# A change to a kernel

A Trainium2 kernel in raw Bass. Each change is traced through the code before it is run; then its result is given, and at the end why.

## The inputs

From the reference program:

~~~python
kernel_name = 'mk_decoder_preln_d1_seqx_r4_1e4f9d'
~~~

The reference program's inputs, by name, type and shape:

~~~text
x: float32 [2, 512, 1024]
ctx_4096: float32 [2, 1024, 1024]
L0_attn_q_codes: int32 [1024, 4096]
L0_attn_q_scales: float32 [8, 4096]
L0_attn_k_codes: int32 [1024, 1024]
L0_attn_k_scales: float32 [8, 1024]
L0_attn_v_codes: int32 [1024, 1024]
L0_attn_v_scales: float32 [8, 1024]
L0_attn_o_codes: int32 [4096, 1024]
L0_attn_o_scales: float32 [32, 1024]
L0_xattn_x1_scale: float32 [1]
L0_xattn_x1_zp: float32 [1]
L0_xattn_x2_scale: float32 [1]
L0_xattn_x2_zp: float32 [1]
L0_ffn_weight: float32 [1024, 1024]
~~~

## The kernel

This version passes the check below. Parts that the changes do not touch are left out, as marked.

~~~python
from contextlib import ExitStack
import numpy as np
import concourse.bass as bass
from concourse import mybir
ALU = mybir.AluOpType
ACT = mybir.ActivationFunctionType
AX_X = mybir.AxisListType.X
F32 = mybir.dt.float32
F16 = mybir.dt.float16
BF16 = mybir.dt.bfloat16
I32 = mybir.dt.int32
P = 128
B, S, D = 2, 512, 1024
NH, NKV, HD, GS = 32, 8, 128, 128
RF = NH // NKV
TT = B * S // P
TB = S // P
KB = D // P
CTX = 1024
NB = D // S
# ... lines 21 to 38 left out
KV_STREAM = 4 * 8
SLOTS = B * RF
N_SLOTS = NKV * SLOTS
# ... lines 42 to 44 left out
NEXT_FROM = SLOTS // 2
# ... lines 46 to 69 left out
CB = D // P
UNITS = CB // B
O_LAG = 3
V_SLOTS = [(0, 2, 2, 4, 6), (6, 6, 7, 9, 11), (11, 11, 12, 14, 16)]
O_BACK = UNITS * O_LAG
N_UNITS = NH * CB
RING = 2
# ... lines 77 to 81 left out
WF_FROM = (NKV - WF_PAIRS + 1) * SLOTS
# ... lines 83 to 98 left out
LATE_UNITS = range(2, UNITS)
# ... lines 100 to 105 left out
def q_index(g, i):
    if isinstance(g, int) and g == 0 and i < NEXT_FROM:
        return STREAM_FIRST + i
    return g * (2 * SLOTS) + (STREAM_FIRST + 2 * i + 1)
def o_index(g, i):
    if isinstance(g, int) and g == 0 and i < NEXT_FROM:
        return STREAM_FIRST + NEXT_FROM + i
    if isinstance(g, int) and g == NKV - 1 and i >= NEXT_FROM:
        return g * (2 * SLOTS) + STREAM_FIRST + NEXT_FROM + i
    return g * (2 * SLOTS) + (STREAM_FIRST + 2 * i)
# ... lines 116 to 123 left out
TURN_BLOCKS = 3 * TURN_STEP + TB
# ... lines 125 to 128 left out
def build(nc, x_in, ctx_in, codes, scales, q_scales, q_scalars, ffn_w, rope_cos, rope_sin, ident_in, mask_in, out):
    with ExitStack() as ctx:
# ... lines 131 to 156 left out
        stats = sb("stats", [P, LN_AT_ONCE, NB, 6], F32)
# ... lines 158 to 175 left out
        o_table = work16[:, ao_w + 2 * TURN_W:ao_w + 2 * TURN_W + 2 * N_SLOTS * UNITS].bitcast(F32).rearrange(
            "p (s c) -> p s c", c=UNITS)
# ... lines 178 to 230 left out
        def x1_rows(t, h=None):
            c0, c1 = (0, CB) if h is None else (h * UNITS, (h + 1) * UNITS)
# ... lines 233 to 238 left out
        def h_bank(t):
            return score_ps if t < TB and t % 2 else side_ps
# ... lines 241 to 248 left out
        def col_ps(b, h):
            return [q_ps, score_ps[:, 0, :], score_ps[:, 1, :], q_ps][b * NB + h]
# ... lines 251 to 299 left out
        q_summed = sem("q_summed")
# ... lines 301 to 304 left out
        exp_done = sem("exp_done")
# ... lines 306 to 324 left out
        col_summed = sem("col_summed")
        cc_ready = sem("cc_ready")
# ... lines 327 to 375 left out
        def unit_of(i, k):
            h, b = divmod(i, B)
            return h + b, (0 if b else UNITS) + k
# ... lines 379 to 388 left out
        def ctx_half(g, i):
            q = (g - 1) * SLOTS + i
# ... lines 391 to 394 left out
        def _(sp):
# ... lines 396 to 452 left out
            def next_pieces(g, i):
                p = g * SLOTS + i
                after = (g, i + 1) if i + 1 < SLOTS else (g + 1, 0)
# ... lines 456 to 458 left out
                if not (known(p) and p + 1 >= N_SLOTS):
# ... lines 460 to 486 left out
            def body(g, with_ctx=False):
                for i in range(SLOTS):
                    p = g * SLOTS + i
# ... lines 490 to 498 left out
                    if known(p) and p == N_SLOTS - 1:
                        sp.wait_ge(q_done, N_SLOTS)
# ... lines 501 to 532 left out
        def _(pe):
# ... lines 534 to 537 left out
            def k_group(m, kb):
                n, head, b = m * KB + kb, m % NKV, m // NKV
                if kb == 0:
                    pe.wait_ge(h_ready, 2 * TB * (b + 1))
# ... lines 542 to 551 left out
                for l in range(2):
                    mm = pe.matmul(k_bank(n), k_codes(head, kb), hT[:, l, kb, b * S:(b + 1) * S],
                                   start=l == 0, stop=l == 1)
                mm.then_inc(k_done, 1)
            def v_group(i, kb):
# ... lines 557 to 562 left out
                mm = three_products(proj_ps[:, i % 2, :], lambda l: hT[:, l, kb, j * P:(j + 1) * P],
                                    lambda l: v_weights[c][:, l, kb * PIECE:(kb + 1) * PIECE], kb == 0, kb == KB - 1)
                if kb == KB - 1:
                    mm.then_inc(v_done, 1)
            def turn_h(t):
                pe.wait_ge(norm_ready, t + 1)
                if t >= 2:
                    pe.wait_ge(h_ready, 2 * t - 2 if t <= TB else 2 * t)
                for u in range(2):
                    for k in range(4):
                        mm = pe.transpose(h_bank(t)[:, u, k * P:(k + 1) * P],
                                          hn[:, t % 4, (4 * u + k) * P:(4 * u + k + 1) * P], ident[:, :])
                    mm.then_inc(h_turned, 1)
            def turn_k_rows():
                pe.wait_ge(k_rows_landed, 16)
                for c in range(KB // 2):
                    mm = pe.transpose(out_ps[:, 0, c * KV_STREAM:(c + 1) * KV_STREAM], k_rows[:, c * P:(c + 1) * P],
                                      ident[0:KV_STREAM, 0:KV_STREAM])
                mm.then_inc(k_rows_turned, 1)
            def turn_scales():
                pe.wait_ge(scale_rows_landed, 16)
                pe.wait_ge(h_ready, 2 * TT)
                for c in range(UNITS):
                    mm = pe.transpose(pv_ps[:, c * P:(c + 1) * P], scale_rows[:, c * P:(c + 1) * P], ident[:, :])
                mm.then_inc(scale_rows_turned, 1)
            def q_part(g, i, kbs):
                h, b = divmod(i, B)
                p = g * SLOTS + i
                if kbs[0] == 0:
                    pe.wait_ge(piece_done, g * SLOTS + (2 * h + 2))
# ... lines 593 to 596 left out
                    elif known(p) and p <= FIRST_PIECES:
                        pe.wait_ge(q_summed, (1, 1, 3)[p - 2])
                    else:
                        pe.wait_ge(q_summed, p)
                for kb in kbs:
                    mm = three_products(q_bank(p), lambda l: w_a[:, l, (h % RING * KB + kb) * P:(h % RING * KB + kb + 1) * P],
                                        lambda l: hT[:, l, kb, b * S:(b + 1) * S], kb == 0, kb == KB - 1)
                if kbs[-1] == KB - 1:
                    mm.then_inc(q_done, 1)
# ... lines 606 to 608 left out
            for t in range(1, TB):
# ... lines 610 to 612 left out
            for t in range(3):
                for kb in range(KB):
                    v_group(t, kb)
                turn_h(TB + t)
# ... lines 617 to 635 left out
            def scores(p, i, g, u):
# ... lines 637 to 645 left out
                if not (known(p) and 3 * p + u < 2):
                    pe.wait_ge(exp_done, p * 3 + (u - 1))
                for qb, off in SCORE_UNITS[u]:
# ... lines 649 to 654 left out
                    mm = pe.matmul(o, q[1], k[0], start=False, stop=True)
                mm.then_inc(s_done[u], 1)
            def weigh(p, i, g):
# ... lines 658 to 663 left out
                order = [(0, 0, 0), (0, 0, 1)] + [(kb, l, m) for kb in range(1, TB) for l, m in ((0, 0), (0, 1), (1, 0))]
                for kb, l, m in order + [(0, 1, 0)]:
                    at = kb + kb * TURN_STEP
                    mm = pe.matmul(pv_ps[:, kb * P:S],
                                   v_sb[:, bass.ds(g, 1), l, b * TB + kb, :].rearrange("p a d -> p (a d)"),
                                   probT[:, m, at:kb + (TB - 1) * TURN_STEP + 1:TURN_STEP, :],
                                   start=(kb, l, m) == (0, 0, 0), stop=(kb, l, m) == (0, 1, 0))
                mm.then_inc(pv_done, 1)
            def o_unit(p, i, k):
# ... lines 673 to 678 left out
                if known(p) and p == O_LAG and k < 2:
                    pe.wait_ge(*((v_ready, V_TILES), (q_summed, FIRST_PIECES))[k])
                else:
                    pe.wait_ge(o_added, p * UNITS + (k - O_BACK - 1))
                for b in range(B):
                    for l in range(2):
                        mm = pe.matmul(o[:, b, :], o_codes[:, h % RING, cb * P:(cb + 1) * P],
                                       ao[:, h % 2, l, b * S:(b + 1) * S], start=l == 0, stop=l == 1)
                mm.then_inc(o_done, 1)
            def slot(g, i):
                p = g * SLOTS + i
                prev = (g, i - 1) if i else (g - 1, SLOTS - 1)
                ahead = (g, i + Q_AHEAD) if i < SLOTS - Q_AHEAD else (g + 1, i + Q_AHEAD - SLOTS)
                has_prev = not (known(p) and p == 0)
                has_ahead = not (known(p) and p >= N_SLOTS - Q_AHEAD)
                has_o = not (known(p) and p < O_LAG)
                if known(p) and p == N_SLOTS - 1:
                    scores(p, i, g, 0)
                    o_unit(p - 1, prev[1], 3)
                    scores(p, i, g, 1)
                    o_unit(p, i, 0)
                    o_unit(p, i, 1)
                    scores(p, i, g, 2)
                    column_sums(0, 0)
                    o_unit(p, i, 2)
                    o_unit(p, i, 3)
                    weigh(p - 1, prev[1], prev[0])
                    o_unit(N_SLOTS, 0, 0)
                    o_unit(N_SLOTS, 0, 1)
                    return
                v_at = V_SLOTS[p] if known(p) and p < O_LAG else None
                if v_at:
                    v_blocks(v_at[0], v_at[1])
                scores(p, i, g, 0)
                if v_at:
                    v_blocks(v_at[1], v_at[2])
                if has_o and not (known(p) and p == O_LAG):
                    o_unit(p - 1, prev[1], 3)
                scores(p, i, g, 1)
                if v_at:
                    v_blocks(v_at[2], v_at[3])
                if has_o:
                    o_unit(p, i, 0)
                if has_ahead:
                    q_part(*ahead, range(0, 1))
                scores(p, i, g, 2)
                if has_ahead:
                    q_part(*ahead, range(1, 3))
                if v_at:
                    v_blocks(v_at[3], v_at[4])
                if has_o:
                    o_unit(p, i, 1)
                if has_ahead:
                    q_part(*ahead, range(3, KB))
                if has_o:
                    o_unit(p, i, 2)
                if has_prev:
                    weigh(p - 1, prev[1], prev[0])
            def two_units(b, k):
                n = TWO_FROM + b * UNITS + k
                if b == 0 and k % 2 == 0:
                    pe.wait_ge(o_codes_done, N_SLOTS - 1 + k // 2)
                if k == 0:
                    pe.wait_ge(ao_ready, (NH - 1) * B + b + 1)
                if b and k < 2:
                    pe.wait_ge(y_copied, k + 2)
                else:
                    pe.wait_ge(o_added, n - 1)
                for x in range(2):
                    for l in range(2):
                        mm = pe.matmul(o_banks[n % 2][:, x, :],
# ... lines 750 to 765 stand in the diff
                    pe.wait_ge(o_joined, len(LATE_UNITS))
                if t >= 2:
                    pe.wait_ge(*((x1_first, 1) if t == 2 else (y_copied, t - 2)))
                for c in range(CB):
                    mm = pe.transpose(o_banks[t % 2][:, c // UNITS, c % UNITS * P:(c % UNITS + 1) * P],
                                      x_acc[:, c, t * P:(t + 1) * P], ident[:, :])
                mm.then_inc(y_turned, 1)
            def turn_i1(t):
                pe.wait_ge(i1_ready, t + 1)
                if t == 0:
                    pe.wait_ge(cc_ready, B * NB)
                if t >= 1:
                    pe.wait_ge(i1T_ready, t)
                i1_ps = q_ps.bitcast(BF16)
                for k in range(KB):
                    mm = pe.transpose(i1_ps[:, k * P:(k + 1) * P], i1[:, t % 2, k * P:(k + 1) * P], ident_b[:, :])
                mm.then_inc(i1_turned, 1)
            def cross(t, halves=range(NB)):
                b = t // TB
                if t < I1_BY_PE:
                    pe.wait_ge(i1T_ready, t + 1)
                else:
                    pe.wait_ge(i1_by_dma[t % 2], 16 * ((t - I1_BY_PE) // 2 + 1))
                for h in halves:
                    if t >= 1:
                        pe.wait_ge(x2_ready, 2 * t - 1 + h)
                    for k in range(KB):
                        mm = pe.matmul(score_ps[:, h, :], i1_T[:, t % 2, k, :],
                                       i2_tile(b * KB + k)[:, h * S:(h + 1) * S],
                                       start=(k == 0), stop=(k == KB - 1))
                    mm.then_inc(xat_done, 1)
            def turn_h3(t):
                pe.wait_ge(h3_ready, t + 1)
                for u in range(2):
                    if t == 0:
                        pe.wait_ge(y_copied, TT - 1)
                    else:
                        pe.wait_ge(h3_split, 2 * t - 1 + u)
                    for k in range(4):
                        mm = pe.transpose(out_ps[:, u, k * P:(k + 1) * P],
                                          h3[t % 2][:, (4 * u + k) * P:(4 * u + k + 1) * P], ident[:, :])
                    mm.then_inc(h3_turned, 1)
            def dense(t):
                if t == 0:
                    pe.wait_ge(wf_turned, 2 * 16 * WF_UNITS)
                for h in range(NB):
                    if t >= 1:
                        pe.wait_ge(y_ready, 2 * t - 1 + h)
                    if t >= H3_BY_PE:
                        for k in range(KB):
                            if h == 0 and k % 4 == 0:
                                pe.wait_ge(h3_up_turned[t % 2][k // 4], 16 * ((t - H3_BY_PE) // 2 + 1))
                            for l in range(2):
                                pe.matmul(proj_ps[:, h, :], h3_T[:, t % 2, 0, k, :],
                                          bw_pair(k // 2, l)[:, k % 2, h * S:(h + 1) * S], start=(k, l) == (0, 0), stop=False)
                        if h == 0:
                            pe.wait_ge(h3_low_turned[t % 2], 16 * ((t - H3_BY_PE) // 2 + 1))
                        for k in range(KB):
                            mm = pe.matmul(proj_ps[:, h, :], h3_T[:, t % 2, 1, k, :],
                                           bw_pair(k // 2, 0)[:, k % 2, h * S:(h + 1) * S], start=False, stop=k == KB - 1)
                        mm.then_inc(ffn_done, 1)
                        continue
                    for k in range(KB):
                        if h == 0 and k % 4 == 0:
                            pe.wait_ge(h3_split, 2 * t + 1 + k // 4)
                        mm = three_products(proj_ps[:, h, :], lambda l: h3_T[:, t % 2, l, k, :],
                                            lambda l: bw_pair(k // 2, l)[:, k % 2, h * S:(h + 1) * S], k == 0, k == KB - 1)
                        if t == 0 and k == 3:
                            turn_i1(h + 1)
                    mm.then_inc(ffn_done, 1)
                    if t == 0 and h == 0:
                        cross(1)
            def body(g, with_ctx=False):
# ... lines 839 to 861 stand in the diff
                if t < H3_BY_PE:
                    turn_h3(t)
                if 0 < t < TT - 1:
                    cross(t + 1)
                dense(t)
        @block.scalar
        def _(act):
            act.dma_start(ident[:, :], ident_in).then_inc(const_landed, 16)
            act.dma_start(swapped[:, 0:P], mask_in).then_inc(const_landed, 16)
            n_root = [0]
            def next_roots(k, c0=0):
                n_root[0] += 1
                act.wait_ge(var_ready, n_root[0])
                act.activation(root[:, 1, c0:c0 + k], root[:, 0, c0:c0 + k], ACT.Sqrt).then_inc(root_ready, 1)
            def piece(n, r, region, up, free):
                w, col = region
                act.wait_ge(piece_scaled, n + 1)
                act.wait_ge(*free)
                act.activation(w[:, 0, col:col + PIECE], stage_s[:, r, :], ACT.Copy, scale=up)\
                    .then_inc(piece_hi, 1)
            def swap(src, done):
                act.activation(swapped[0:64, :], src[64:128, :], ACT.Copy)
                act.activation(swapped[64:128, :], src[0:64, :], ACT.Copy).then_inc(done, 1)
            def h_part(t):
                for u in range(2):
                    act.wait_ge(h_turned, 2 * t + u + 1)
                    act.activation(hT[:, 0, 4 * u:4 * u + 4, t * P:(t + 1) * P],
                                   h_bank(t)[:, u, :].rearrange("p (k t) -> p k t", k=4), ACT.Copy, scale=H_UP)\
                        .then_inc(h_hi, 1)
            def v_scales(m):
                act.wait_ge(v_landed[m % V_STAGES], 32 * (m // V_STAGES + 1))
                act.activation(v_scaled_in(m), v_scaled_in(m), ACT.Copy, scale=W_UP).then_inc(v_up, 1)
            def v_upper(m):
                act.wait_ge(v_scaled, m + 1)
                act.activation(v_piece(m, 0), v_scaled_in(m), ACT.Copy).then_inc(v_hi, 1)
            def k_evict(m, kb):
                act.wait_ge(k_done, m * KB + kb + 1)
                if m >= 2:
                    act.wait_ge(*((k_cosed, k_joined)[kb], m - 1))
                act.activation(k_sum_of(m, kb), k_bank(m * KB + kb), ACT.Copy, scale=k_scale_of(m, kb))\
                    .then_inc(k_first, 1)
            def k_swap(m):
                act.wait_ge(k_joined, m + 1)
                if m:
                    act.wait_ge(k_summed, m)
                if m == K_TILES - 2:
                    act.wait_ge(q_summed, 1)
                swap(k_sum_of(m, 0), k_swapped)
            def late_swaps():
                act.wait_ge(k_joined, K_TILES)
                y = k_sum_of(K_TILES - 1, 0)
                act.activation(late_swap[0:64, :], y[64:128, :], ACT.Copy)
                act.activation(late_swap[64:128, :], y[0:64, :], ACT.Copy).then_inc(k_swapped, 1)
            def late_upper():
                act.wait_ge(k_summed, K_TILES)
                act.activation(k_part(K_TILES - 1, 0), late_rot, ACT.Copy).then_inc(k_hi, 1)
            def k_upper(m):
                act.wait_ge(k_summed, m + 1)
                if m % NKV == NKV // 2:
                    act.wait_ge(v_scaled, 2 * V_STAGES)
                act.activation(k_part(m, 0), rot[:, :], ACT.Copy).then_inc(k_hi, 1)
            def v_evict(i):
                act.wait_ge(v_done, i + 1)
                act.activation(v_part(i, 0), proj_ps[:, i % 2, :].rearrange("p (h d) -> p h d", h=RF), ACT.Copy,
                               scale=1.0 / (H_UP * W_UP)).then_inc(v_hi_done, 1)
            def q_swap(p):
# ... lines 928 to 930 left out
                if not (known(p) and p == 0):
                    act.wait_ge(q_summed, p)
                swap(q_bank(p), q_swapped)
            def q_hi(p):
                act.wait_ge(q_summed, p + 1)
# ... lines 936 to 938 left out
            def exps(p, i, u):
# ... lines 940 to 947 left out
                ins.then_inc(exp_done, 1)
            def o_cut(p, i):
# ... lines 950 to 953 left out
                if not (known(p) and p < RING * B):
                    act.wait_ge(o_done, p * UNITS - O_BACK)
# ... lines 956 to 967 left out
            def ao_part(p, i):
                h, b = divmod(i, B)
                act.wait_ge(pv_done, p + 1)
                if not (known(p) and p < 2 * B):
                    act.wait_ge(o_done, p * UNITS + (-UNITS * b - CB))
                act.activation(ao[:, h % 2, 0, b * S:(b + 1) * S], pv_ps, ACT.Copy, scale=O_UP / P_UP)\
                    .then_inc(ao_hi, 1)
# ... lines 975 to 996 left out
            def slot(g, i, with_ctx=False):
                p = g * SLOTS + i
                has_prev = not (known(p) and p == 0)
                has_next = not (known(p) and p >= N_SLOTS - 1)
                has_ahead = not (known(p) and p >= N_SLOTS - Q_AHEAD)
# ... lines 1002 to 1032 left out
                if known(p) and p == N_SLOTS - 1:
                    prob_split(p, 1)
                    o_cut(p, i)
                    column_part(0, 0)
                    ao_part(p - 1, i - 1)
                    return
                if has_prev:
                    ao_part(p - 1, (i - 1) % SLOTS)
# ... lines 1041 to 1126 left out
            act.preload_act_table(ACT.Exp)
            v_evict(V_HERE - 1)
            wf_sign(0)
            def body(g, with_ctx=False):
                for i in range(SLOTS):
                    slot(g, i, with_ctx)
            def column_part(b, h):
                act.wait_ge(col_summed, b * NB + h + 1)
                act.activation(cc[:, b, h * S:(h + 1) * S], col_ps(b, h), ACT.Identity, scale=scal[:, 6:7],
                               bias=scal[:, 10:11]).then_inc(cc_ready, 1)
            def y_copy(t):
                act.wait_ge(y_turned, t + 1)
                act.activation(x1_rows(t), o_banks[t % 2][:, :, :].rearrange("p h (k t) -> p (h k) t", t=P), ACT.Copy)\
                    .then_inc(y_copied, 1)
            def x1_round(t):
                act.wait_ge(x1_clipped, t - 1)
                act.activation(xn[t % 2], xn[t % 2], ACT.Copy, bias=ROUND).then_inc(x1_rounded, 1)
            def x1_scale(t):
                act.wait_ge(x1_normed, t + 1)
                act.activation(xn[t % 2], xn[t % 2], ACT.Identity, scale=scal[:, 4:5],
                               bias=scal[:, 1:2]).then_inc(x1_scaled, 1)
            def x1_sum(t):
                if t < 2:
                    act.wait_ge(x1_shifted, t + 1)
                else:
                    act.wait_ge(x1_rounded, t - 1)
                if t == 0:
                    act.wait_ge(prob_turned, TURNED * N_SLOTS)
                if t >= 2 + I1_BY_PE:
                    act.wait_ge(i1_by_dma[t % 2], 16 * ((t - 2 - I1_BY_PE) // 2 + 1))
                elif t >= 2:
                    act.wait_ge(i1_turned, t - 1)
                act.activation(i1[:, t % 2, :], xn[t % 2], ACT.Copy, bias=0.0 if t < 2 else -(ROUND + Q_MID),
                               accum_out=sums[:, 4 + t % 2:5 + t % 2]).then_inc(i1_ready, 1)
            def o_scale(k):
                n = TWO_FROM + UNITS + k
                act.wait_ge(o_done, n + 1)
                for x in range(2):
                    cb = 2 * k + x
                    ins = act.activation(late_unit(k)[:, x, :], o_banks[n % 2][:, x, :], ACT.Copy,
                                         scale=o_now[:, (NH - 1) % 2, cb:cb + 1])
                ins.then_inc(o_scaled, 1)
            def i1_T_part(t):
                act.wait_ge(i1_turned, t + 1)
                if t == 0:
                    act.wait_ge(pv_done, N_SLOTS)
                act.activation(i1_T[:, t % 2, :, :].rearrange("p k t -> p (k t)"),
                               q_ps.bitcast(BF16), ACT.Copy).then_inc(i1T_ready, 1)
            def h3_part(t):
                for u in range(2):
                    act.wait_ge(h3_turned, 2 * t + u + 1)
                    act.activation(h3_T[:, t % 2, 0, 4 * u:4 * u + 4, :],
                                   out_ps[:, u, :].rearrange("p (k t) -> p k t", k=4), ACT.Copy, scale=H_UP)\
                        .then_inc(h3_hi, 1)
            def h3_high(t):
                act.wait_ge(h3_ready, t + 1)
                for u in range(2):
                    if t > H3_BY_PE:
                        act.wait_ge(h3_up_turned[(t - 1) % 2][u], 16 * ((t - 1 - H3_BY_PE) // 2 + 1))
                    act.activation(h3_halves[:, 0, u * S:(u + 1) * S], h3[t % 2][:, u * S:(u + 1) * S], ACT.Copy, scale=H_UP)\
                        .then_inc(h3_upper, 1)
            each_group(act, body)
            act.preload_act_table(ACT.Sqrt)
            wf_upper(WF_UNITS - 1)
# ... lines 1191 to 1204 stand in the diff
            y_copy(5)
            next_roots(3)
            y_copy(6)
            y_copy(7)
            for t in range(TT):
                more = t + 2 < TT
                if 0 < t < I1_BY_PE - 1:
                    i1_T_part(t + 1)
                if t:
                    next_roots(2 if more else 1)
                if t >= H3_BY_PE:
                    h3_high(t)
                if t == 0:
                    h3_part(t)
                    x1_scale(1)
                if more:
                    x1_scale(t + 2)
                if t == 0:
                    x1_sum(1)
                    i1_T_part(1)
                if more:
                    x1_round(t + 2)
                if 0 < t < H3_BY_PE:
                    h3_part(t)
                if more:
                    x1_sum(t + 2)
        @block.gpsimd
        def _(pool):
            def sine(swap_done, n, done):
                pool.wait_ge(swap_done, n + 1)
                pool.tensor_tensor(swapped[:, :], swapped[:, :], sin_t[:, :], ALU.mult).then_inc(done, 1)
            def norm(qb):
                at, w, col = SCORE_AT[qb], (qb + 1) * P, SCORE_COL[qb]
                return pool.tensor_scalar(prob[:, at:at + w], prob[:, at:at + w], row_inv[:, col:col + 1], P_UP,
                                          ALU.mult, ALU.mult)
            def prob_rest(p, part):
                pool.wait_ge(prob_hi[part], p + 1)
                for at, to, w in prob_runs(part):
                    ins = pool.tensor_tensor(prob16[:, 1, to:to + w], prob[:, at:at + w], prob16[:, 0, to:to + w],
                                             ALU.subtract)
                ins.then_inc(prob_lo[part], 1)
            def q_lo(p):
                pool.wait_ge(q_hi_done, p + 1)
                pool.tensor_tensor(q_sb[:, 1, :], rot[:, :], q_sb[:, 0, :], ALU.subtract).then_inc(q_ready, 1)
            def k_convert(m):
                pool.wait_ge(k_landed[m % 2], 16 * (m // 2 + 1))
                pool.tensor_scalar(k_codes(m // 2, m % 2 * 4, PIECE), stage_c[:, m % 2, :], -CODE_ZERO, 1.0,
                                   ALU.add, ALU.mult).then_inc(k_cut, 1)
            def v_lower(m):
                pool.wait_ge(v_hi, m + 1)
                pool.tensor_tensor(v_piece(m, 1), v_scaled_in(m), v_piece(m, 0), ALU.subtract).then_inc(v_cut, 1)
            def k_join(m):
                pool.wait_ge(k_rest, (m + 1) * K_BY_DVE)
                pool.tensor_tensor(k_sum_of(m, 0), k_sum_of(m, 0), k_sum_of(m, 1), ALU.add).then_inc(k_joined, 1)
            def k_lower(m):
                pool.wait_ge(k_hi, m + 1)
                pool.tensor_tensor(k_part(m, 1), rot[:, :], k_part(m, 0), ALU.subtract).then_inc(k_ready, 1)
            pool.wait_ge(const_landed, 16 * 2)
            pool.tensor_copy(ident_b[:, :], ident[:, :]).then_inc(const_ready, 1)
            pool.memset(mask_b[:, 0:S - P], 0.0)
            pool.tensor_copy(mask_b[:, S - P:S], swapped[:, 0:P]).then_inc(const_ready, 1)
            k_convert(0)
            k_convert(1)
# ... lines 1268 to 1308 left out
            def body(g, with_ctx=False):
                for i in range(SLOTS):
                    p = g * SLOTS + i
                    if with_ctx:
                        q = (g - 1) * SLOTS + i
# ... lines 1314 to 1316 left out
                    if not (known(p) and p >= N_SLOTS - 1):
# ... lines 1318 to 1333 left out
                    if not (known(p) and p >= N_SLOTS - Q_AHEAD):
# ... lines 1335 to 1363 left out
        def _(dve):
# ... lines 1365 to 1370 left out
            def row_stats(c, t, rows=x1_rows):
                for h in range(NB):
                    ins = dve.bn_stats(stats[:, c, h, :], rows(t, h))
                return ins
            def row_roots(k, last, c0=0, between=lambda: None):
                cs = slice(c0, c0 + k)
                then_own(last)
                for c in range(c0, c0 + k):
                    ins = dve.bn_aggr(mean_var[:, c, :], stats[:, c, :, :])
                then_own(ins)
                dve.tensor_scalar(root[:, 0, cs], mean_var[:, cs, 1], EPS, None, ALU.add).then_inc(var_ready, 1)
                between()
                n_root[0] += 1
                dve.wait_ge(root_ready, n_root[0])
                then_own(dve.reciprocal(root[:, 2, cs], root[:, 1, cs]))
                then_own(dve.tensor_tensor(root[:, 3, cs], root[:, 2, cs], root[:, 0, cs], ALU.mult))
                then_own(dve.tensor_tensor(root[:, 3, cs], root[:, 3, cs], root[:, 2, cs], ALU.mult))
                then_own(dve.tensor_scalar(root[:, 3, cs], root[:, 3, cs], -0.5, 1.5, ALU.mult, ALU.add))
                then_own(dve.tensor_tensor(root[:, 3, cs], root[:, 3, cs], root[:, 2, cs], ALU.mult))
# ... lines 1390 to 1447 left out
            def h_stats(t):
                dve.wait_ge(x_landed[t], 16)
                last_stats[0] = row_stats(t % TB, t, lambda t, h: x_acc[:, t, h * S:(h + 1) * S])
            last_stats = [None]
            def h_norm(t):
                if t >= TB:
                    dve.wait_ge(h_turned, 2 * (t - TB) + 2)
                normalise(hn[:, t % TB, :], x_acc[:, t, :], t % TB).then_inc(norm_ready, 1)
# ... lines 1456 to 1469 left out
            row_roots(2, last_stats[0], 0, lambda: h_stats(2))
# ... lines 1471 to 1473 left out
            row_roots(2, last_stats[0], 2, k_scales)
# ... lines 1475 to 1490 left out
            row_roots(2, last_stats[0], 0, lambda: v_scale(7))
# ... lines 1492 to 1497 left out
            row_roots(2, last_stats[0], 2, lambda: k_add(0, 5))
# ... lines 1499 to 1529 left out
            def q_sum(p):
# ... lines 1531 to 1536 left out
                dve.tensor_tensor(rot[:, :], q_bank(p), swapped[:, :], ALU.add).then_inc(q_summed, 1)
            def scale_table():
                dve.wait_ge(scale_rows_turned, 1)
                turned = pv_ps.rearrange("p (c r) -> p r c", c=UNITS)
# ... lines 1541 to 1602 left out
            def o_scales(g, i, last=None):
# ... lines 1604 to 1607 left out
                dve.tensor_copy(o_now[:, of[1] % 2, :],
                                o_table[:, bass.ds(of[0] * SLOTS + of[1] * B, B), :].rearrange("p s c -> p (s c)"))\
                    .then_inc(o_now_ready, 1)
                return j
            def o_add(p, i, k):
                h, cb = unit_of(i, k)
                dve.wait_ge(o_done, p * UNITS + (k + 1 - O_BACK))
# ... lines 1615 to 1622 left out
            def add_two(b, k):
                dve.wait_ge(o_done, TWO_FROM + b * UNITS + k + 1)
                u = o_banks[k % 2]
                for x in range(2):
                    y, cb = x_acc[:, 2 * k + x, b * S:(b + 1) * S], 2 * k + x
                    ins = dve.scalar_tensor_tensor(y, u[:, x, :], o_now[:, (NH - 1) % 2, cb:cb + 1], y, ALU.mult, ALU.add)
                ins.then_inc(o_added, 1)
            def ao_rest(p, i):
                h, b = divmod(i, B)
                dve.wait_ge(ao_hi, p + 1)
                dve.scalar_tensor_tensor(ao[:, h % 2, 1, b * S:(b + 1) * S], pv_ps, O_UP / P_UP,
                                         ao[:, h % 2, 0, b * S:(b + 1) * S], ALU.mult, ALU.subtract)\
                    .then_inc(ao_ready, 1)
            def slot(g, i):
                p = g * SLOTS + i
                has_prev = not (known(p) and p == 0)
                has_next = not (known(p) and p >= N_SLOTS - 1)
                has_ahead = not (known(p) and p >= N_SLOTS - Q_AHEAD)
# ... lines 1641 to 1643 left out
                if known(p) and p == N_SLOTS - 1:
# ... lines 1645 to 1651 left out
                    dve.wait_ge(exp_done, p * 3 + 2)
                    dve.reciprocal(row_inv[:, 0:3], row_sum[:, 0:3]).then_inc(inv_ready[0], 1)
                    dve.wait_ge(exp_done, p * 3 + 3)
# ... lines 1655 to 1661 left out
                    ao_rest(p - 1, i - 1)
                    for k in range(UNITS):
                        o_add(N_SLOTS, 0, k)
                    dve.wait_ge(o_now_ready, j)
                    return
                if has_o and i % B:
                    j = o_scales(g, i)
                if i or known(p):
                    maxima(p, i, 0)
                if known(p) and p == 0:
                    wf_difference(0)
                if has_next:
                    q_sum(p + 1)
                if not (i or known(p)):
                    maxima(p, i, 0)
                if has_o and not (known(p) and p == O_LAG):
                    o_add(p - 1, (i - 1) % SLOTS, 3)
                maxima(p, i, 1)
                if has_o:
                    if i % B:
                        dve.wait_ge(o_now_ready, j)
                    o_add(p, i, 0)
                maxima(p, i, 2)
                if known(p) and p < 3:
                    (late_join, late_sum, late_lower)[p]()
                dve.wait_ge(exp_done, p * 3 + 2)
                dve.reciprocal(row_inv[:, 0:3], row_sum[:, 0:3]).then_inc(inv_ready[0], 1)
                if has_piece:
                    piece_scale(n, i % 2)
                dve.wait_ge(exp_done, p * 3 + 3)
                dve.reciprocal(row_inv[:, 3:4], row_sum[:, 3:4]).then_inc(inv_ready[1], 1)
                if known(p) and wf_late(p) is not None:
                    wf_lower(wf_late(p))
                if has_piece:
                    piece_lo(n, i % 2, q_region(i), Q_UP)
                if has_o:
                    o_add(p, i, 1)
                if known(p) and wf_early(p) is not None:
                    wf_difference(wf_early(p))
                if has_o:
                    o_add(p, i, 2)
                if has_ahead:
                    q_cos(p + Q_AHEAD)
                if has_prev:
                    ao_rest(p - 1, (i - 1) % SLOTS)
                if known(p) and 0 < p < O_LAG:
                    v_rest(V_HERE + p - 1)
            def body(g, with_ctx=False):
                for i in range(SLOTS):
                    slot(g, i)
            def x1_part():
                dve.wait_ge(y_turned, 1)
                dve.wait_ge(xs_landed[0], 16)
                y = o_banks[0][:, :, :].rearrange("p h (k t) -> p (h k) t", t=P)
                dve.tensor_tensor(x1_rows(0), y, by_block(xs[:, 0, :]), ALU.add).then_inc(x1_first, 1)
            def x1_stats(c, t):
                dve.wait_ge(*((x1_ready, t) if t else (x1_first, 1)))
                return row_stats(c, t)
            def x1_norm(t, c):
                normalise(by_block(xn[t % 2]), x1_rows(t), c).then_inc(x1_normed, 1)
            def x1_quant(t):
                dve.wait_ge(x1_scaled, t + 1)
                then_own(dve.tensor_scalar(xn[t % 2], xn[t % 2], 0.0, ROUND, ALU.max, ALU.add))
                dve.tensor_scalar(xn[t % 2], xn[t % 2], ROUND + QMAX, ROUND + Q_MID,
                                  ALU.min, ALU.subtract).then_inc(x1_shifted, 1)
            def x2_part(t, between=lambda: None):
                b = t // TB
# ... lines 1729 to 1738 stand in the diff
                for h in range(NB):
                    x1 = x1_rows(t, h)
                    ins = dve.scalar_tensor_tensor(x1, by_block((rot, swapped)[h][:, :]), scal[:, 9:10], x1,
                                                   ALU.mult, ALU.add)
                then_own(ins)
            def h3_norm(t):
                normalise(by_block(h3[t % 2]), x1_rows(t), 0).then_inc(h3_ready, 1)
            def h3_lo(t):
                for u in range(2):
                    dve.wait_ge(h3_hi, 2 * t + u + 1)
                    dve.scalar_tensor_tensor(h3_T[:, t % 2, 1, 4 * u:4 * u + 4, :],
                                             out_ps[:, u, :].rearrange("p (k t) -> p k t", k=4), H_UP,
                                             h3_T[:, t % 2, 0, 4 * u:4 * u + 4, :],
                                             ALU.mult, ALU.subtract).then_inc(h3_split, 1)
            def h3_low(t):
                dve.wait_ge(h3_upper, 2 * (t - H3_BY_PE) + 2)
                if t > H3_BY_PE:
                    dve.wait_ge(h3_low_turned[(t - 1) % 2], 16 * ((t - 1 - H3_BY_PE) // 2 + 1))
                dve.scalar_tensor_tensor(h3_halves[:, 1, :], h3[t % 2], H_UP, h3_halves[:, 0, :],
                                         ALU.mult, ALU.subtract).then_inc(h3_lower, 1)
            def y_part(t, h):
                dve.wait_ge(ffn_done, 2 * t + h + 1)
                x2 = x1_rows(t, h)
                dve.scalar_tensor_tensor(x2, by_block(proj_ps[:, h, :]), 1.0 / (H_UP * F_UP), x2, ALU.mult, ALU.add)\
                    .then_inc(y_ready, 1)
            each_group(dve, body)
            for k in range(UNITS):
# ... lines 1766 to 1777 stand in the diff
            x2_part(0, lambda: x1_stats(2, 2))
            row_roots(3, row_stats(0, 0))
            h3_norm(0)
            for t in range(TT):
                more = t + 2 < TT
                if t:
                    x2_part(t)
                    last = row_stats(0, t)
                if more and t:
                    last = x1_stats(1, t + 2)
                if t:
                    row_roots(2 if more else 1, last)
                    h3_norm(t)
                if t == 0:
                    x1_norm(1, 1)
                    h3_lo(t)
                    x1_norm(2, 2)
                    x1_quant(1)
                elif more:
                    x1_norm(t + 2, 1)
                if t:
                    y_part(t - 1, 0)
                if t >= H3_BY_PE:
                    h3_low(t)
                if t:
                    y_part(t - 1, 1)
                if 0 < t < H3_BY_PE:
                    h3_lo(t)
            y_part(TT - 1, 0)
            y_part(TT - 1, 1)
def _pairs_apart(w):
    r, n = w.shape
    return w.reshape(r, n // HD, HD // 2, 2).transpose(0, 1, 3, 2).reshape(r, n)
def _stream(q, k, v, o, rows):
    q, k = _pairs_apart(q), _pairs_apart(k)
    def heads(w, h, half):
        t = w[:, h * HD:(h + 1) * HD].reshape(KB, rows, HD)[half * 4:half * 4 + 4]
        return t.transpose(1, 0, 2).reshape(rows, PIECE)
    pieces = []
    for c in range(2):
        pieces += [heads(k, c * RF + h, half) for h in range(RF) for half in range(2)]
    for c in range(2):
        pieces += [v.reshape(KB, rows, NKV * HD)[kb][:, c * PIECE:(c + 1) * PIECE] for kb in range(KB)]
    pieces += [heads(q, h, half) for h in range(RF) for half in range(2)]
    o = o.reshape(NH, rows, D)
    for g in range(NKV):
        for i in range(SLOTS):
            for _, (kind, a, b) in slot_pieces(i, g == 0, g == NKV - 1):
                if kind == "O":
                    pieces.append(o[g * RF + b][:, a * PIECE:(a + 1) * PIECE])
                else:
                    pieces.append(heads(q, (g if i < NEXT_FROM else g + 1) * RF + a, b))
    return np.ascontiguousarray(np.stack(pieces))
def _rope_tables():
    e = np.arange(0, HD, 2, dtype=np.float32) / np.float32(HD)
    inv = (1.0 / (10000.0 ** e.astype(np.float64)).astype(np.float32)).astype(np.float32)
    f = inv[:, None] * np.arange(S, dtype=np.float32)[None, :]
    undo = np.float32(1.0 / (H_UP * W_UP))
    c = np.cos(f.astype(np.float64)).astype(np.float32) * undo
    s = np.sin(f.astype(np.float64)).astype(np.float32) * undo
    return np.concatenate([c, c]), np.concatenate([-s, s])
def kernel(**inputs):
    import concourse.bacc as _bacc
# ... lines 1841 to 1868 left out
~~~

## The check

Each version is built for the chip and then run in the instruction-level simulator with its race detector on. The run must end, and the outputs must be finite and agree with the reference within bounds. A version can fail by a data race, a semaphore race, a deadlock, NaN or inf, wrong values, a read of memory that it has not written, or a refusal by the build. The simulator fills memory that was never written with NaN and refuses most reads of bytes that still belong to an earlier tile.

## Change 1, to the kernel above

~~~diff
--- before.py
+++ after.py
@@ -750,16 +750,18 @@
                                        o_codes[:, (NH - 1) % RING, (2 * k + x) * P:(2 * k + x + 1) * P],
                                        ao[:, (NH - 1) % 2, l, b * S:(b + 1) * S], start=l == 0, stop=l == 1)
                 mm.then_inc(o_done, 1)
-            def column_sums(b, h):
+            def column_sums(b, h, ks=range(KB)):
                 if (b, h) == (0, 0):
                     pe.wait_ge(scal_ready, 1)
                     pe.wait_ge(ctx_free, 2 * B * KB + 1)
-                pe.wait_ge(*[(q_summed, N_SLOTS), (exp_done, 3 * N_SLOTS - 1), (exp_done, 3 * N_SLOTS), (cc_ready, 1)]
-                           [b * NB + h])
-                for k in range(KB):
+                if ks[0] == 0:
+                    pe.wait_ge(*[(q_summed, N_SLOTS), (exp_done, 3 * N_SLOTS - 1), (exp_done, 3 * N_SLOTS), (cc_ready, 1)]
+                               [b * NB + h])
+                for k in ks:
                     mm = pe.matmul(col_ps(b, h), ones_b[:, :], i2_tile(b * KB + k)[:, h * S:(h + 1) * S],
                                    start=(k == 0), stop=(k == KB - 1))
-                mm.then_inc(col_summed, 1)
+                if ks[-1] == KB - 1:
+                    mm.then_inc(col_summed, 1)
             def turn_y(t):
                 pe.wait_ge(o_added, N_UNITS - UNITS if t < TB else N_UNITS - len(LATE_UNITS))
                 if t >= TB:
@@ -839,23 +841,31 @@
                 for i in range(SLOTS):
                     slot(g, i)
             each_group(pe, body)
-            column_sums(0, 1)
+            column_sums(0, 1, range(0, 3))
             o_unit(N_SLOTS, 0, 2)
-            column_sums(1, 0)
+            column_sums(0, 1, range(3, 5))
             o_unit(N_SLOTS, 0, 3)
-            for k in range(UNITS):
-                two_units(0, k)
-            for t in range(TB):
-                turn_y(t)
+            column_sums(0, 1, range(5, KB))
+            two_units(0, 0)
+            column_sums(1, 0, range(0, 2))
+            two_units(0, 1)
+            column_sums(1, 0, range(2, 4))
+            two_units(0, 2)
+            column_sums(1, 0, range(4, 6))
+            two_units(0, 3)
+            column_sums(1, 0, range(6, KB))
+            turn_y(0)
+            turn_y(1)
             weigh(N_SLOTS - 1, SLOTS - 1, NKV - 1)
+            turn_y(2)
+            turn_y(3)
             column_sums(1, 1)
             two_units(1, 0)
             two_units(1, 1)
+            two_units(1, 2)
             turn_i1(0)
-            two_units(1, 2)
-            cross(0, (0,))
             two_units(1, 3)
-            cross(0, (1,))
+            cross(0)
             for t in range(TB, TT):
                 turn_y(t)
             for t in range(TT):
@@ -1191,14 +1201,14 @@
             column_part(0, 1)
             column_part(1, 0)
             y_copy(1)
+            ao_part(N_SLOTS - 1, SLOTS - 1)
             next_roots(1)
             y_copy(2)
             y_copy(3)
-            ao_part(N_SLOTS - 1, SLOTS - 1)
             x1_scale(0)
-            column_part(1, 1)
             x1_sum(0)
             i1_T_part(0)
+            column_part(1, 1)
             for u in LATE_UNITS:
                 o_scale(u)
             y_copy(4)
@@ -1729,10 +1739,10 @@
                 dve.wait_ge(i1_ready, t + 1)
                 then_own(dve.tensor_tensor(sums[:, 6:7], sums[:, 4 + t % 2:5 + t % 2], scal[:, 7:8], ALU.mult))
                 for h in range(NB):
+                    if h:
+                        between()
                     dve.wait_ge(xat_done, 2 * t + h + 1)
                     y = (rot, swapped)[h][:, :]
-                    if h:
-                        between()
                     dve.scalar_tensor_tensor(y, score_ps[:, h, :], sums[:, 6:7], cc[:, b, h * S:(h + 1) * S],
                                              ALU.add, ALU.add).then_inc(x2_ready, 1)
                 dve.wait_ge(x2_ready, 2 * t + 2)
@@ -1766,12 +1776,11 @@
                 add_two(0, k)
             x1_part()
             wf_lower(WF_UNITS - 1)
-            row_roots(1, x1_stats(0, 0))
+            row_roots(1, x1_stats(0, 0), 0, lambda: ao_rest(N_SLOTS - 1, SLOTS - 1))
             dve.wait_ge(prob_lo[1], N_SLOTS)
             x1_norm(0, 0)
-            ao_rest(N_SLOTS - 1, SLOTS - 1)
+            add_two(1, 0)
             x1_quant(0)
-            add_two(1, 0)
             add_two(1, 1)
             x1_stats(1, 1)
             dve.wait_ge(cc_ready, B * NB)
~~~

### Trace

1. The hunks, in order.
 - `column_sums` gains `ks`. The per-bank wait runs only when `ks[0] == 0`, and `col_summed` rises only when `ks[-1] == KB - 1`. Banks are `q_ps` and `score_ps`.
 - The PE tail: column sums (0,1) and (1,0) are cut up among `o_unit` and `two_units`. `turn_y(0..1)` go before the last `weigh`. `two_units(1, 2)` goes before `turn_i1(0)`, and `cross(0)` becomes one call after `two_units(1, 3)`.
 - The ACT tail: `ao_part(N_SLOTS - 1, ...)` moves up before `next_roots(1)`, and `column_part(1, 1)` moves down from before `x1_sum(0)` to after `i1_T_part(0)`.
 - `x2_part`: `between()` moves ahead of the `xat_done` wait.
 - The DVE tail: `ao_rest` becomes the `between` of the first `row_roots`, and `add_two(1, 0)` goes before `x1_quant(0)`.

2. Constants: SLOTS = 2·4 = 8, N_SLOTS = 64, CB = 8, UNITS = 4, N_UNITS = 256, KB = 8, B·NB = 4. The values used for `two_units` take TWO_FROM as 248, which fits N_UNITS − 2·UNITS; its own line is left out.

3. Does the cut-up accumulation keep its counts? For (0,1) the ranges are 0–2, 3–4, 5–7. The first has `ks[0] == 0`, so it waits `exp_done` 191; the last ends at 7, so `col_summed` goes to 2. For (1,0) the ranges are 0–1, 2–3, 4–5, 6–7, with a wait for 192 at the first and `col_summed` = 3 at the end. `start=(k == 0)` and `stop=(k == KB - 1)` each occur once per group. (0,0) and (1,1) use the full range. The values 1, 2, 3, 4 match `col_summed, b * NB + h + 1`.

4. Can an interleaved matmul clear the open group's bits? The Trainium skill's PSUM page says a first matmul clears the bits of its whole 2 KiB bank over the quadrants it writes, so a neighbour in the same bank would spoil the partial sum. The open groups sit in `score_ps[:, 0, :]` and `score_ps[:, 1, :]`. The interleaved units write `o_banks[n % 2]` or `o`; their definitions are left out. The later uses (`turn_y` in `o_banks`, `cross` in `score_ps`) treat them as separate. Nothing printed shows an overlap; this stays unproven rather than faulty.

5. Does moving `weigh` after `turn_y(0)`, `turn_y(1)` starve anything? Both wait `o_added` 252, given by `add_two(0, 3)` on DVE; for t < 2 no further wait follows. `weigh(63)` then gives `pv_done` 64. ACT runs `y_copy(1)`, which needs `y_turned` 2 and has it, then `ao_part(63, 7)`, which needs `pv_done` 64 and `o_done` 252 − 4 − 8 = 240. Both arrive. `ao_hi` becomes 64.

6. Does the DVE callback meet ACT in the right order? `row_roots` increments `var_ready` and then calls `between()`, that is `ao_rest`, which waits `ao_hi` 64. ACT gives that before its `next_roots(1)`, so neither is stuck. ACT then takes the square root, DVE wakes on `root_ready`, and `ao_ready` reaches 64. The callback touches `ao` and `pv_ps`, not `root`.

7. PE next: `turn_y(2)` waits `x1_first` 1, given by `x1_part()`; `turn_y(3)` waits `y_copied` 1, given by `y_copy(1)`. ACT goes on through `y_copy(2)` and `y_copy(3)`, so `y_copied` = 3. `column_sums(1, 1)` waits `cc_ready` 1, long given by `column_part(0, 0)`, and writes `q_ps`; `col_summed` = 4. `two_units(1, 0)` waits `ao_ready` 31·2 + 2 = 64 and `y_copied` 2. `two_units(1, 1)` waits `y_copied` 3. Both pass.

8. `two_units(1, 2)`: n = 254, wait `o_added` 253. DVE gives 253 with `add_two(1, 0)`, now ahead of `x1_quant(0)`, needing only `o_done` 253 from `two_units(1, 0)`. This passes, so the moved DVE line serves the moved PE line.

9. PE now stands at `turn_i1(0)`. Its lines are unchanged: `pe.wait_ge(i1_ready, t + 1)` and `if t == 0: pe.wait_ge(cc_ready, B * NB)`. Thus it needs `i1_ready` 1 and `cc_ready` 4. The second wait protects `q_ps`, because `col_ps(1, 1)` is `q_ps` and the transposes write `q_ps.bitcast(BF16)`. Who gives 4? The printed increments of `cc_ready` are those of `column_part`, called as (0,0) in the last slot, then (0,1), (1,0) and (1,1) in the ACT tail.

10. Where is the fourth call on ACT? The new order is `x1_scale(0)`, `x1_sum(0)`, `i1_T_part(0)`, `column_part(1, 1)`. `x1_scale(0)` waits `x1_normed` 1, given by `x1_norm(0, 0)`. `x1_sum(0)` waits `x1_shifted` 1, given by `x1_quant(0)`, and `prob_turned`; it then gives `i1_ready` 1. `i1_T_part(0)` opens with `act.wait_ge(i1_turned, t + 1)`, that is 1. At that point `cc_ready` = 3.

11. `i1_turned` is incremented by `mm.then_inc(i1_turned, 1)` inside `turn_i1`, whose first call on PE is `turn_i1(0)`; the calls `turn_i1(h + 1)` stand in `dense(0)`, later in the same stream. So ACT waits for `turn_i1(0)`, and `turn_i1(0)` waits for `cc_ready` 4, which only the ACT line behind the waiting one can give. The cycle is closed. Each engine runs its own stream, and a wait at its head holds what follows.

12. Could another engine break it? DVE runs `x1_quant(0)` and then `add_two(1, 1)`, which needs `o_done` 254 from `two_units(1, 1)` and has it. `x1_stats(1, 1)` follows, then `dve.wait_ge(cc_ready, B * NB)`: it too stops at 4. The printed Pool lines give neither `cc_ready` nor `i1_turned`. Before the change `column_part(1, 1)` stood ahead of `x1_sum(0)`, so ACT gave the fourth count before waiting for the transposes. That cycle was absent.

13. The remaining hunk, `between()` before `xat_done`, lies in `x2_part(0)`, after DVE's `cc_ready` 4 wait, and is never reached. The same holds for the merged `cross(0)` and for `two_units(1, 3)`.

14. Could a fault be met earlier? The `q_ps` rewrite by `column_sums(1, 1)` is ordered by `cc_ready` 1 after the only reader of (0,0). The `score_ps` groups start after the `exp_done` counts. No unordered pair appears in the printed lines before the stop.

15. Weighing: the ACT–PE cycle over `i1_turned` 1 and `cc_ready` 4 holds on every schedule, with DVE caught behind it. The only other doubt, the bank of the interleaved units, is not supported by printed lines. The forecast is a hang in the tail, with ACT at `i1_T_part(0)` and PE at `turn_i1(0)`.

Verdict before the run: it deadlocks (chance of passing: 2 in 100).

### Result

The version deadlocked.

~~~text
DeadlockException: Deadlock detected!
simulate(): machine quiescent with 43 timeline(s) still parked — deadlock:
  core 0 I-10070: parked on SemWait { wait: SyncWait { sync_type: semaphore, id: 187, ant_name: Some("o_scaled"), wait_mode: sem_ge_imm, wait_value: Some(1), wait_reg: None }, receive_overhead_ns: 35 }
  core 0 I-12492: parked on SemWait { wait: SyncWait { sync_type: semaphore, id: 197, ant_name: Some("cc_ready"), wait_mode: sem_ge_imm, wait_value: Some(4), wait_reg: None }, receive_overhead_ns: 11 }
  core 0 I-1251: parked on SemWait { wait: SyncWait { sync_type: semaphore, id: 249, ant_name: Some("y_ready"), wait_mode: sem_ge_imm, wait_value: Some(2), wait_reg: None }, receive_overhead_ns: 0 }
  core 0 I-5918: parked on SemWait { wait: SyncWait { sync_type: semaphore, id: 197, ant_name: Some("cc_ready"), wait_mode: sem_ge_imm, wait_value: Some(4), wait_reg: None }, receive_overhead_ns: 29 }
[cut]
~~~

## Trying a fix

Steps 9 to 11 found this fault: the two instructions parked on `cc_ready` at 4 fit `turn_i1(0)` and DVE's wait. `o_scaled` at 1 needs `o_scale`, behind ACT's stuck `i1_T_part(0)`. The repair must give the fourth count before that call; following `x1_sum(0)` keeps the intended early sum.

~~~diff
--- before.py
+++ after.py
@@ -1208,6 +1208,6 @@
             x1_scale(0)
             x1_sum(0)
+            column_part(1, 1)
             i1_T_part(0)
-            column_part(1, 1)
             for u in LATE_UNITS:
                 o_scale(u)
~~~

`column_part(1, 1)` needs `col_summed` 4, which PE gives before `two_units(1, 0)`, so ACT reaches `cc_ready` 4 without any transpose. `turn_i1(0)` then has both counts, and `i1_T_part(0)` follows. No count changes. The remaining risk is a fault that the stop hid: the merged `cross(0)`, the moved `between()`, or a left-out alias behind the earlier `turn_y` and later `weigh`. The printed waits support all of these, so a pass is likely. Chance of passing: 88 in 100.

The patched version passed the check.

The run confirms the cycle as the cause and the swap as its cure; the patched version was not run on a chip. It gives up only `column_part(1, 1)` behind `i1_T_part(0)`. "Without any transpose" is false: the `y_copy` calls ahead wait for `turn_y`'s `pe.transpose`; the transposes of `turn_i1(0)` are the ones it does not need. "The earlier `turn_y` and later `weigh`" has the order wrong: the diff moves the last `weigh` up, ahead of `turn_y(2)` and `turn_y(3)`. No printed wait supports a "left-out alias". The other hunks passed together; none was run alone.

## Why change 1 failed

The rule comes from the code: an engine runs its stream in order, so two streams stop for good when each waits for an increment that stands behind the other's wait. Before the change `column_part(1, 1)` stood ahead of `x1_sum(0)`, and so ahead of the wait for the transposes. A chip would hang as well (not run): the Trainium skill's debugging page names unsatisfiable semaphore waits as a cause of hangs.

The trace in hindsight. The forecast was right, and steps 9 to 11 decided it. Recounted: 252 − 4 − 8 = 240 in step 5, 31·2 + 2 = 64 in step 7, 254 − 1 = 253 in step 8. Step 2 took 248 for `TWO_FROM` from a left-out line; the unit count 64·4 − 12 + 4 = 248 agrees. Steps 1 and 5 misread one move: `turn_y(0)` and `turn_y(1)` stood before the last `weigh` already, and it is `weigh` that moved up past `turn_y(2)` and `turn_y(3)`; the waits that step 5 counts hold in the new order. Step 4 rested on left-out bank definitions. The patched version keeps the cut-up sums and passed, so the simulator found no accumulation spoiled by the interleaving; that settles nothing about the chip. The trace named no second fault, and none showed.

To carry over. When a call that raises a semaphore moves down past a wait on the same engine, follow that wait to the engine that answers it and check that its own earlier waits do not need the moved increment, directly or through a further engine.
